# A change to a kernel

A Trainium2 kernel in Tile for eight cores. Each change is traced through the code before it is run; then its result is given, and at the end why.

## The inputs

From the reference program:

~~~python
kernel_name = 'mk_prb_d1_jaxref_r8_d83dfd'
_drawn_inputs = setup_float32
def setup_float32(seed: int=0):
    np.random.seed(seed)
    _w = jnp.asarray
    def _L0_attn_setup():
        import jax, jax.numpy as jnp
        import numpy as np
        H = 32
        G = 8
        D = 128
        HID = 512
        THETA = 10000.0
        def _rope(x, pos):
            half = D // 2
            inv_freq = 1.0 / THETA ** (jnp.arange(0, half, dtype=jnp.float32) / half)
            ang = pos[:, None].astype(jnp.float32) * inv_freq[None, :]
            cos = jnp.cos(ang)[None, None]
            sin = jnp.sin(ang)[None, None]
            x1, x2 = (x[..., :half], x[..., half:])
            return jnp.concatenate([x1 * cos - x2 * sin, x1 * sin + x2 * cos], axis=-1)
        key = jax.random.key(0)
        ks = jax.random.split(key, 9)
        s = 0.02
        return {'hidden_states': jax.random.normal(ks[0], (1, 256, HID), jnp.float32), 'Wq': jax.random.normal(ks[1], (HID, H * D), jnp.float32) * s, 'bq': jnp.zeros((H * D,), jnp.float32), 'Wk': jax.random.normal(ks[2], (HID, G * D), jnp.float32) * s, 'bk': jnp.zeros((G * D,), jnp.float32), 'Wv': jax.random.normal(ks[3], (HID, G * D), jnp.float32) * s, 'bv': jnp.zeros((G * D,), jnp.float32), 'Wo': jax.random.normal(ks[4], (H * D, HID), jnp.float32) * s, 'bo': jnp.zeros((HID,), jnp.float32)}
    _L0_attn_in = _L0_attn_setup()
    def _L0_ffn_setup():
        import jax, jax.numpy as jnp
        import numpy as np
        ALPHA = 32
        R = 16
        SCALING = ALPHA / R
        key = jax.random.key(0)
        k1, k2, k3, k4 = jax.random.split(key, 4)
        B_, S, D = (4, 256, 512)
        H, r, O = (8, R, 512)
        x = jax.random.normal(k1, (B_, S, D), dtype=jnp.float32)
        A = jax.random.normal(k2, (H, r, D), dtype=jnp.float32) * 0.02
        Bm = jax.random.normal(k3, (H, O, r), dtype=jnp.float32) * 0.02
        Wr = jax.random.normal(k4, (H, D), dtype=jnp.float32) * 0.02
        br = jnp.zeros((H,), dtype=jnp.float32)
        return {'x': x, 'A': A, 'B': Bm, 'Wr': Wr, 'br': br}
    _L0_ffn_in = _L0_ffn_setup()
    _d = {'L0_attn_hidden_states': _L0_attn_in['hidden_states'], 'L0_attn_Wq': _L0_attn_in['Wq'], 'L0_attn_bq': _L0_attn_in['bq'], 'L0_attn_Wk': _L0_attn_in['Wk'], 'L0_attn_bk': _L0_attn_in['bk'], 'L0_attn_Wv': _L0_attn_in['Wv'], 'L0_attn_bv': _L0_attn_in['bv'], 'L0_attn_Wo': _L0_attn_in['Wo'], 'L0_attn_bo': _L0_attn_in['bo'], 'L0_ffn_A': _L0_ffn_in['A'], 'L0_ffn_B': _L0_ffn_in['B'], 'L0_ffn_Wr': _L0_ffn_in['Wr'], 'L0_ffn_br': _L0_ffn_in['br']}
    _x0 = _d['L0_attn_hidden_states']
    _d['L0_attn_hidden_states'] = jax.random.normal(jax.random.fold_in(jax.random.key(0), 1), (1, 1024, 512), dtype=_x0.dtype)
    del _x0
    return _d
def setup_float32(seed=0):
    import zlib
    import numpy as np
    out = dict(_drawn_inputs(seed))
    spreads = {'L0_attn_bq': (0.0, 0.8),
     'L0_attn_bk': (0.0, 0.8),
     'L0_attn_bv': (0.0, 0.1),
     'L0_attn_bo': (0.0, 0.1),
     'L0_ffn_br': (0.0, 0.1)}
    factors = {'L0_attn_Wq': 6.127, 'L0_attn_Wk': 5.973}
    for name, (base, spread) in spreads.items():
        noise = np.random.default_rng([zlib.crc32(name.encode()), seed]).standard_normal(out[name].shape)
        drawn = base * np.exp(spread * noise) if base else spread * noise
        out[name] = jnp.asarray(drawn.astype(out[name].dtype))
    for name, factor in factors.items():
        out[name] = (out[name] * factor).astype(out[name].dtype)
    return out
def setup_inputs():
    return {k: jnp.asarray(v).astype(jnp.bfloat16) for k, v in setup_float32(0).items()}
~~~

## The kernel

This version passes the check below.

~~~python
import numpy as np
import ml_dtypes
from concourse import mybir, bass
F32 = mybir.dt.float32
BF = mybir.dt.bfloat16
ACT = mybir.ActivationFunctionType
ALU = mybir.AluOpType
AX = mybir.AxisListType
ALL = ("core_a", "core_b", "hbm")
GROUPS = [list(range(8))]
S = 1024
HID = 512
D = 128
H = 4
KT = HID // 128
NT = S // 128
CW = HID // 8
EPS = 1e-5
SAFE_LO = 1e-30
SAFE_HI = 1e30
MASKED = -3.0e38
def input_shard_spec():
    return {
        "L0_attn_Wq": (None, ALL),
        "L0_attn_bq": (ALL,),
        "L0_attn_Wk": (None, ALL),
        "L0_attn_bk": (ALL,),
        "L0_attn_Wv": (None, ALL),
        "L0_attn_bv": (ALL,),
        "L0_attn_Wo": (ALL, None),
        "L0_attn_bo": (ALL,),
        "L0_ffn_B": (None, ALL, None),
    }
def _tables():
    half = D // 2
    inv = (1.0 / 10000.0 ** (np.arange(half, dtype=np.float32) / half)).astype(np.float32)
    ang = inv[:, None] * np.arange(S, dtype=np.float32)[None, :]
    c, s = np.cos(ang), np.sin(ang)
    cos = np.concatenate([c, c], 0)
    sin = np.concatenate([s, -s], 0)
    return cos.astype(ml_dtypes.bfloat16), sin.astype(ml_dtypes.bfloat16)
def _consts():
    ident = np.eye(128, dtype=np.float32)
    return ident.astype(ml_dtypes.bfloat16)
def kernel(tc, ins, outs):
    nc = tc.nc
    x = ins["L0_attn_hidden_states"]
    out = outs[0]
    cos_np, sin_np = _tables()
    cos_d = nc.inline_tensor(cos_np, name="rope_cos")
    sin_d = nc.inline_tensor(sin_np, name="rope_sin")
    const_d = nc.inline_tensor(_consts(), name="pe_consts")
    pid = nc.sync.partition_id()
    with (
        tc.sbuf_pool(name="w", bufs=1) as wp,
        tc.sbuf_pool(name="st", bufs=2) as sp,
        tc.sbuf_pool(name="pp", bufs=24) as pp,
        tc.psum_pool(name="ps", bufs=3) as ps,
        tc.psum_pool(name="pm", bufs=3) as pm,
        tc.psum_pool(name="pc", bufs=1) as pc,
    ):
        warm = wp.tile([128, HID], BF, name="warm")
        nc.gpsimd.memset(warm[:], 0.0)
        epsc = wp.tile([128, 1], F32, name="epsc")
        nc.gpsimd.memset(epsc[:], EPS)
        wact = wp.tile([128, 1], F32, name="wact")
        nc.scalar.activation(wact[:], epsc[:], ACT.Abs_reciprocal_sqrt)
        v1 = wp.tile([128, NT, D + 1], BF, name="v1")
        nc.gpsimd.memset(v1[:, :, D:D + 1], 1.0)
        wps = ps.tile([128, HID], F32, name="wps", tag="s")
        def keep_warm(n):
            for _ in range(n):
                nc.tensor.matmul(wps[:], lhsT=warm[:, 0:128], rhs=warm[:], start=True, stop=True)
        cst = wp.tile([128, 128], BF, name="cst")
        ident = cst[:, 0:128]
        wk = wp.tile([128, KT, D], BF, name="wk")
        wv = wp.tile([128, KT, D], BF, name="wv")
        wq = wp.tile([128, KT, H * D], BF, name="wq")
        wo = wp.tile([128, H, HID], BF, name="wo")
        cos = wp.tile([128, S], BF, name="cos")
        sin = wp.tile([128, S], BF, name="sin")
        braw = wp.tile([8, D], BF, name="braw")
        xp = [wp.tile([128, 2, HID], BF, name=f"x{c}") for c in range(2)]
        xu = wp.tile([64, HID], BF, name="xu")
        xv2 = x[0].rearrange("(c t p) f -> c p t f", t=2, p=128)
        wqv = ins["L0_attn_Wq"][:, :].rearrange("(k p) n -> p k n", p=128)
        xo = wp.tile([128, NT, CW], BF, name="xo")
        a_raw = wp.tile([128, HID], BF, name="a_raw")
        wr_raw = wp.tile([8, HID], BF, name="wr_raw")
        b_raw = wp.tile([CW, 8, 16], BF, name="b_raw")
        bob = wp.tile([128, CW], BF, name="bob")
        brb = wp.tile([128, 8], BF, name="brb")
        def early_loads():
            nc.sync.dma_start(out=xp[0][:, 0], in_=xv2[0, :, 0])
            nc.scalar.dma_start(out=cst[:], in_=const_d[:, :])
            nc.sync.dma_start(out=xp[0][:, 1], in_=xv2[0, :, 1])
            nc.scalar.dma_start(out=wk[:], in_=ins["L0_attn_Wk"][:, :].rearrange("(k p) n -> p k n", p=128))
            nc.sync.dma_start(out=xp[1][:], in_=xv2[1])
            nc.sync.dma_start(out=wq[:, :, 0:256], in_=wqv[:, :, 0:256])
            nc.sync.dma_start(out=wq[:, :, 256:512], in_=wqv[:, :, 256:512])
            nc.gpsimd.dma_start(out=braw[4:5, :], in_=ins["L0_attn_bk"][:].rearrange("(h d) -> h d", d=D))
            nc.gpsimd.dma_start(out=braw[0:4, :], in_=ins["L0_attn_bq"][:].rearrange("(h d) -> h d", d=D))
            nc.gpsimd.dma_start(out=bvraw[:], in_=ins["L0_attn_bv"][:].rearrange("(h d) -> h d", d=D))
            nc.gpsimd.dma_start(out=a_raw[:], in_=ins["L0_ffn_A"][:, :, :].rearrange("h r d -> (h r) d"))
            nc.sync.dma_start(out=xu[:], in_=x[0, bass.ds(pid * 64 + 512, 64), :])
            nc.sync.dma_start(out=wv[:], in_=ins["L0_attn_Wv"][:, :].rearrange("(k p) n -> p k n", p=128))
            nc.sync.dma_start(out=cos[:], in_=cos_d[:, :])
            nc.sync.dma_start(out=sin[:], in_=sin_d[:, :])
        def late_loads():
            nc.sync.dma_start(out=wo[:], in_=ins["L0_attn_Wo"][:, :].rearrange("(h p) n -> p h n", p=128))
            nc.sync.dma_start(out=wr_raw[:], in_=ins["L0_ffn_Wr"][:, :])
            nc.sync.dma_start(out=b_raw[:], in_=ins["L0_ffn_B"][:, :, :].rearrange("h o r -> o h r"))
            nc.sync.dma_start(out=xo[:], in_=x[0].rearrange("(i p) f -> p i f", p=128)[:, :, bass.ds(pid * CW, CW)])
            nc.sync.dma_start(out=bob[:], in_=ins["L0_attn_bo"][:].partition_broadcast(128))
            nc.sync.dma_start(out=brb[:], in_=ins["L0_ffn_br"][:].partition_broadcast(128))
        bcol = wp.tile([128, 8], F32, name="bcol")
        bvcol = wp.tile([128, 1], F32, name="bvcol")
        bvraw = wp.tile([1, D], BF, name="bvraw")
        def bias_columns():
            bt = pm.tile([128, 8], BF, name="bt", tag="m")
            nc.tensor.transpose(bt[:, 0:5], braw[0:5, :], ident[0:5, 0:5])
            nc.scalar.activation(bcol[:, 0:5], bt[:, 0:5], ACT.Copy)
        def value_bias():
            bt = pm.tile([128, 8], BF, name="bt", tag="m")
            nc.tensor.transpose(bt[:, 0:1], bvraw[:], ident[0:1, 0:1])
            nc.vector.tensor_copy(bvcol[:], bt[:, 0:1])
        xns = {}
        xt = lambda t: xu[:] if t == "u" else xp[t // 2][:, t % 2, :]
        rows = lambda t: slice(0, 64) if t == "u" else slice(0, 128)
        xnTa = wp.tile([128, KT, S], BF, name="xnT")
        xnT = [xnTa[:, :, c * 256:c * 256 + 256] for c in range(4)]
        qkT = [wp.tile([128, H + 1, 256], BF, name=f"qkT{c}") for c in range(4)]
        lns = {}
        def bn(t):
            st = sp.tile([128, 6], F32, name="bst", tag="bst", bufs=5)
            nc.vector.bn_stats(st[rows(t)], xt(t))
            lns[t] = [st]
        def aggr(t):
            mv = sp.tile([128, 2], F32, name="mv", tag="mv", bufs=5)
            nc.vector.bn_aggr(mv[rows(t)], lns[t][0][rows(t)])
            rs = sp.tile([128, 1], F32, name="rs", tag="rs", bufs=5)
            nc.scalar.activation(rs[rows(t)], mv[rows(t), 1:2], ACT.Abs_reciprocal_sqrt, bias=epsc[rows(t)])
            lns[t] += [mv, rs]
        def norm(t):
            st, mv, rs = lns[t]
            xn = sp.tile([128, HID], BF, name="xn", tag="xn", bufs=5)
            nc.vector.tensor_scalar(xn[rows(t)], xt(t), mv[rows(t), 0:1], rs[rows(t)], op0=ALU.subtract, op1=ALU.mult)
            xns[t] = xn
        xuT = wp.tile([128, KT, 64], BF, name="xuT")
        def flip_upper():
            tp = pm.tile([128, KT, 64], BF, name="tu", tag="m")
            for k in range(KT):
                nc.tensor.transpose(tp[:, k, :], xns["u"][0:64, k * 128:(k + 1) * 128], ident[0:64, 0:64])
            nc.vector.tensor_copy(xuT[:], tp[:])
        def transpose_to(dst, xn, act=False, bank=None):
            if bank is None:
                tp = pm.tile([128, KT, 128], BF, name="tp", tag="m")
            else:
                tp = pc.tile([128, 2 * KT, 128], BF, name=f"tq{bank}", tag=f"c{bank}")[:, 0:KT]
            for k in range(KT):
                nc.tensor.transpose(tp[:, k, :], xn[:, k * 128:(k + 1) * 128], ident)
            if act:
                nc.scalar.activation(dst, tp[:], ACT.Copy)
            else:
                nc.vector.tensor_copy(dst, tp[:])
        def flip(t, xn, act):
            transpose_to(xnT[t // 2][:, :, (t % 2) * 128:(t % 2) * 128 + 128], xn, act, t % 2)
        groups = ((4, 0), (1, 2), (3,))
        rope_in = {}
        proj = {}
        def project_mm(c, gi, cols=slice(0, 256)):
            if c not in proj:
                proj[c] = [None] * 3, sp.tile([128, H + 1, 256], BF, name="qb", tag="qb", bufs=4)
            qs, qb = proj[c]
            if qs[gi] is None:
                if c == 3 and gi < 2:
                    qs[gi] = pc.tile([128, 2, 256], F32, name="q", tag=f"c{gi}")
                else:
                    qs[gi] = ps.tile([128, 2, 256], F32, name="q", tag="s")
            for n, u in enumerate(groups[gi]):
                w = wk if u == 4 else wq[:, :, u * D:(u + 1) * D]
                for k in range(KT):
                    nc.tensor.matmul(qs[gi][:, n, cols], lhsT=w[:, k, :], rhs=xnT[c][:, k, cols], start=k == 0, stop=k == KT - 1)
        def project_out_sb(c, gi):
            qs, qb = proj[c]
            for n, u in enumerate(groups[gi]):
                if c == 3 and gi > 0:
                    nc.vector.tensor_scalar(qb[:, u, :], qs[gi][:, n, :], bcol[:, u:u + 1], None, op0=ALU.add)
                else:
                    nc.scalar.activation(qb[:, u, :], qs[gi][:, n, :], ACT.Identity, bias=bcol[:, u:u + 1])
        def project_swap(c):
            qb = proj[c][1]
            sw = sp.tile([128, H + 1, 256], BF, name="sw", tag="sw", bufs=3)
            nc.sync.dma_start(out=sw[0:64], in_=qb[64:128])
            nc.sync.dma_start(out=sw[64:128], in_=qb[0:64])
            rope_in[c] = qb, sw
        def project(c, mid=None):
            for gi in range(3):
                project_mm(c, gi)
                project_out_sb(c, gi)
                if gi == 1 and mid:
                    mid()
            project_swap(c)
        def value_steps(c, act=False):
            vp = pm.tile([128, 2, D], F32, name="vp", tag="m")
            for a in range(2):
                for k in range(KT):
                    nc.tensor.matmul(vp[:, a], lhsT=xnT[c][:, k, a * 128:(a + 1) * 128], rhs=wv[:, k, :], start=k == 0, stop=k == KT - 1)
                if a == 0:
                    yield
            if act:
                nc.scalar.activation(v1[:, 2 * c:2 * c + 2, 0:D], vp[:], ACT.Copy)
            else:
                nc.vector.tensor_copy(v1[:, 2 * c:2 * c + 2, 0:D], vp[:])
        def value(c, act=False):
            for _ in value_steps(c, act):
                pass
        ropes = {}
        def rope_cos(c, eng):
            qb = proj[c][1]
            ra = sp.tile([128, H + 1, 256], BF, name="ra", tag="ra")
            eng.tensor_tensor(ra[:], qb[:], table(cos, c), op=ALU.mult)
            ropes[c] = ra
        rope_out = {}
        def rope_rb(c):
            rope_out[c] = sp.tile([128, H + 1, 256], BF, name="rb", tag="rb")
            nc.vector.tensor_tensor(rope_out[c][:], rope_in[c][1][:], table(sin, c), op=ALU.mult)
        def rope_add(c):
            nc.vector.tensor_tensor(qkT[c][:], ropes[c][:], rope_out[c][:], op=ALU.subtract)
        def rope_sin(c):
            rope_rb(c)
            rope_add(c)
        def table(t, c):
            return t[:, c * 256:c * 256 + 256].unsqueeze(1).to_broadcast([128, H + 1, 256])
        scale = 1.0 / float(np.sqrt(D))
        probs = {}
        rall = wp.tile([128, NT, 2, 2], F32, name="rall")
        def score(i, j):
            s = ps.tile([128, 512], F32, name="s", tag="s")
            nc.tensor.matmul(s[:], lhsT=qkT[j // 2][:, 4, (j % 2) * 128:(j % 2) * 128 + 128], rhs=qkT[i // 2][:, 0:4, (i % 2) * 128:(i % 2) * 128 + 128], start=True, stop=True)
            p = pp.tile([128, H, 128], BF, name="p", tag="p")
            nc.scalar.activation(p[:].rearrange("p h q -> p (h q)"), s[:], ACT.Exp, scale=scale)
            if j == i:
                nc.gpsimd.affine_select(out=p[:], in_=p[:], pattern=[[0, H], [1, 128]], base=0, channel_multiplier=-1, compare_op=ALU.is_ge, fill=0.0)
            probs[i, j] = p
        ctx = {}
        def pv(i, h, j):
            if h == 0 and j == 0:
                ctx[i] = [pc.tile([128, 2, 256], F32, name=f"c{b}", tag=f"c{b}")[:, :, 0:D + 1] for b in range(2)]
            if i == NT - 1 and h == 3 and j == 0:
                ctx["h3"] = ps.tile([128, 2, 256], F32, name="c3", tag="s")[:, 0, 0:D + 1]
            dst = ctx["h3"] if i == NT - 1 and h == 3 else ctx[i][h // 2][:, h % 2, :]
            nc.tensor.matmul(dst, lhsT=probs[i, j][:, h, :], rhs=v1[:, j, :], start=j == 0, stop=j == i)
        ctn = {}
        ctT = {}
        def normalise(i, b):
            c = ctx[i][b]
            r = rall[:, i, b]
            nc.vector.reciprocal(r, c[:, :, D])
            cn = sp.tile([128, 2, D], BF, name="cn", tag=f"cn{b}")
            nc.vector.tensor_tensor(cn[:], c[:, :, 0:D], r.unsqueeze(2).to_broadcast([128, 2, D]), op=ALU.mult)
            ctn[i, b] = cn
        def normalise_head(n):
            c = ctx[NT - 1][1][:, 0, :] if n == 0 else ctx["h3"]
            r = rall[:, NT - 1, 1, n:n + 1]
            nc.vector.reciprocal(r, c[:, D:D + 1])
            cn = sp.tile([128, D], BF, name="cnh", tag=f"cnh{n}")
            nc.vector.tensor_scalar(cn[:], c[:, 0:D], r, None, op0=ALU.mult)
            ctn["h", n] = cn
        def flip_head(n):
            tp = pm.tile([128, D], BF, name="ctp", tag="m")
            nc.tensor.transpose(tp[:], ctn["h", n][:], ident)
            ct = sp.tile([128, D], BF, name="cth", tag=f"cth{n}")
            nc.vector.tensor_scalar(ct[:], tp[:], bvcol[:], None, op0=ALU.add)
            ctT["h", n] = ct
        def flip_ctx(i, b):
            tp = pm.tile([128, 2, D], BF, name="ctp", tag="m")
            for n in range(2):
                nc.tensor.transpose(tp[:, n, :], ctn[i, b][:, n, :], ident)
            ct = sp.tile([128, 2, D], BF, name="ct", tag=f"ct{b}")
            nc.vector.tensor_scalar(ct[:], tp[:], bvcol[:], None, op0=ALU.add)
            ctT[i, b] = ct
        ops = {}
        def project_out(i, b):
            if b == 0:
                ops[i] = pm.tile([128, HID], F32, name="op", tag="m")
            for n in range(2):
                nc.tensor.matmul(ops[i][:], lhsT=ctT[i, b][:, n, :], rhs=wo[:, 2 * b + n, :], start=b == 0 and n == 0, stop=b == 1 and n == 1)
            if b == 1:
                part = sp.tile([128, HID], BF, name="part", tag="part", bufs=3)
                nc.scalar.activation(part[:], ops[i][:], ACT.Copy)
                send(i, part)
        xoT = wp.tile([128, KT, 128], BF, name="xoT")
        def ffn_rows():
            nc.sync.dma_start(out=xoT[:], in_=xnTa[:, :, bass.ds(pid * 128, 128)])
        xb = wp.tile([128, NT, CW], F32, name="xb")
        def ffn_a():
            nc.gpsimd.tensor_tensor(xb[:], xo[:], bob[:].unsqueeze(1).to_broadcast([128, NT, CW]), op=ALU.add)
            wt = pm.tile([128, KT, 8], BF, name="wt", tag="m")
            for k in range(KT):
                nc.tensor.transpose(wt[:, k, :], wr_raw[:, k * 128:(k + 1) * 128], ident[0:8, 0:8])
            wrT = wp.tile([128, KT, 8], BF, name="wrT")
            nc.vector.tensor_copy(wrT[:], wt[:])
            return wrT
        aT = wp.tile([128, KT, 128], BF, name="aT")
        def ffn_at():
            tp = pm.tile([128, KT, 128], BF, name="ta", tag="m")
            for k in range(KT):
                nc.tensor.transpose(tp[:, k, :], a_raw[:, k * 128:(k + 1) * 128], ident)
            return (tp,)
        def ffn_at_out(tp):
            nc.scalar.activation(aT[:], tp[:], ACT.Copy)
        def ffn_b():
            bt2 = pm.tile([128, CW], BF, name="bt2", tag="m")
            nc.tensor.transpose(bt2[:], b_raw[:].rearrange("p h r -> p (h r)"), ident[0:CW, 0:CW])
            bT = wp.tile([128, CW], BF, name="bT")
            nc.scalar.activation(bT[:], bt2[:], ACT.Copy)
            return bT
        def ffn_c(wrT):
            lo = pm.tile([128, 256], F32, name="lo", tag="m")
            for k in range(KT):
                nc.tensor.matmul(lo[:, 128:136], lhsT=xoT[:, k, :], rhs=wrT[:, k, :], start=k == 0, stop=k == KT - 1)
            for k in range(KT):
                nc.tensor.matmul(lo[:, 0:128], lhsT=xoT[:, k, :], rhs=aT[:, k, :], start=k == 0, stop=k == KT - 1)
            low = sp.tile([128, 136], F32, name="low", tag="low")
            nc.vector.tensor_copy(low[:], lo[:, 0:136])
            lg = sp.tile([128, 8], F32, name="lg", tag="lg")
            nc.vector.tensor_tensor(lg[:], low[:, 128:136], brb[:], op=ALU.add)
            mx = sp.tile([128, 1], F32, name="mx", tag="mx")
            nc.vector.tensor_reduce(mx[:], lg[:], AX.X, ALU.max, negate=True)
            ex = sp.tile([128, 8], F32, name="ex", tag="ex")
            sm = sp.tile([128, 1], F32, name="sm", tag="sm")
            nc.scalar.activation(ex[:], lg[:], ACT.Exp, bias=mx[:], accum_out=sm[:])
            return low, ex, sm
        def ffn_d(low, ex, sm):
            rc = sp.tile([128, 1], F32, name="rc", tag="rc")
            nc.vector.reciprocal(rc[:], sm[:])
            sc = sp.tile([128, 8], F32, name="sc", tag="sc")
            nc.vector.tensor_scalar(sc[:], ex[:], rc[:], 16.0, op0=ALU.mult, op1=ALU.mult)
            ls = sp.tile([128, 8, 16], BF, name="ls", tag="ls")
            nc.vector.tensor_tensor(ls[:], low[:, 0:128].rearrange("p (h r) -> p h r", h=8), sc[:].unsqueeze(2).to_broadcast([128, 8, 16]), op=ALU.mult)
            return ls
        recv = wp.tile([128, NT, 9, CW], BF, name="recv")
        spans = [(0, 3), (4, 5), (6, 6), (7, 7)]
        ow = [wp.tile([128, b - a + 1, CW], BF, name=f"o{n}") for n, (a, b) in enumerate(spans)]
        evs = [wp.tile([128, b - a + 1, 8, CW], BF, name=f"ev{n}") for n, (a, b) in enumerate(spans)]
        lsA = wp.tile([128, 8, 128], BF, name="lsA")
        votes = wp.tile([1, 8, NT * H], F32, name="votes")
        ones = wp.tile([128, 1], BF, name="ones")
        nc.gpsimd.memset(ones[:], 1.0)
        ov = out[0].rearrange("(i p) f -> p i f", p=128)
        with tc.collective(replica_groups=GROUPS, shared_outs=[recv[:, i, 0:8, :] for i in range(NT)] + [t[:] for t in evs + [lsA, votes]] + [xnTa[:, :, 512:1024]], sems=15) as cc:
            def exchange(src, dst, sem):
                inc = cc.remote_dma_broadcast_einops(dst, src, remote_sem=sem, rearrange="R p (S f) -> S p R f")
                cc.wait_inc(sem, inc, acquire=[dst])
            def send(i, part):
                exchange(part[:], recv[:, i, 0:8, :], cc.sems[i])
            def reduce(*tiles):
                for i in tiles:
                    n = next(n for n, (a, b) in enumerate(spans) if a <= i <= b)
                    with nc.allow_low_precision(reason="nine addends summed in float32, rounded once"):
                        nc.vector.tensor_reduce(ow[n][:, i - spans[n][0], :], recv[:, i].rearrange("p r f -> p f r"), AX.X, ALU.add)
            def allgather(src, dst, sem, pattern):
                inc = cc.remote_dma_broadcast_einops(dst[:], src, remote_sem=sem, repeat=pattern)
                cc.wait_inc(sem, inc, acquire=[dst[:]])
            def gather(n):
                allgather(ow[n][:], evs[n], cc.sems[9 + n], "R p i f -> S p i R f")
            def store(n):
                a, b = spans[n]
                nc.sync.dma_start(out=ov[:, a:b + 1, :], in_=evs[n][:].rearrange("p i r f -> p i (r f)"))
            def ffn_e(ls):
                lt = pm.tile([128, 128], BF, name="lt", tag="m")
                nc.tensor.transpose(lt[:], ls[:].rearrange("p h r -> p (h r)"), ident)
                lsT = wp.tile([128, 128], BF, name="lsT")
                nc.vector.tensor_copy(lsT[:], lt[:])
                allgather(lsT[:], lsA, cc.sems[8], "R p f -> S p R f")
            def ffn_f(bT):
                acc = pm.tile([128, NT, CW], F32, name="acc", tag="m")
                for i in range(NT):
                    nc.tensor.matmul(acc[:, i, :], lhsT=lsA[:, i, :], rhs=bT[:], start=True, stop=True)
                nc.vector.tensor_tensor(recv[:, :, 8, :], acc[:], xb[:], op=ALU.add)
            ffn = []
            hcol = [slice(0, 320), slice(320, 512)]
            extra = {}
            def attend(i):
                nxt = [(i + 2, i + 2)] + [(i + 2, j) for j in range(i + 2)] if i + 2 < NT else []
                pvs = [(h, j) for h in range(H) for j in range(i + 1)]
                half = len(pvs) // 2
                every = len(pvs) / max(len(nxt), 1)
                done = 0
                for n, (h, j) in enumerate(pvs):
                    while done < len(nxt) and n >= done * every:
                        score(*nxt[done])
                        done += 1
                    pv(i, h, j)
                    if n == half - 1:
                        normalise(i, 0)
                    if i < NT - 1 and n == len(pvs) - 1:
                        normalise(i, 1)
                    if i == NT - 1:
                        if n == 23:
                            normalise_head(0)
                        if n == 31:
                            normalise_head(1)
                        if n == 26:
                            flip_ctx(i, 0)
                        if n == 31:
                            flip_head(0)
                    if n == (half // 2 if i < 6 else half // 2 + 3):
                        flip_ctx(i - 1, 0)
                        flip_ctx(i - 1, 1)
                    if n == (half + half // 2 if i < NT - 1 else 23):
                        project_out(i - 1, 0)
                        project_out(i - 1, 1)
                    for f in extra.get((i, n * 8 // len(pvs)), ()) if n == 0 or n * 8 // len(pvs) != (n - 1) * 8 // len(pvs) else ():
                        f()
            with tc.manual_schedule():
                early_loads()
                keep_warm(5)
                bn(0)
                aggr(0)
                norm(0)
                bn(1)
                aggr(1)
                flip(0, xns[0], False)
                project_mm(0, 0, slice(0, 128))
                norm(1)
                flip(1, xns[1], True)
                for gi in range(1, 3):
                    project_mm(0, gi, slice(0, 128))
                bn(2)
                bn(3)
                aggr(2)
                aggr(3)
                norm(2)
                norm(3)
                bn("u")
                project_mm(0, 0, slice(128, 256))
                bias_columns()
                fa = ffn_at()
                project_out_sb(0, 0)
                flip(2, xns[2], False)
                aggr("u")
                project_mm(0, 1, slice(128, 256))
                project_out_sb(0, 1)
                flip(3, xns[3], False)
                norm("u")
                project_mm(0, 2, slice(128, 256))
                project_out_sb(0, 2)
                project_swap(0)
                value(0, True)
                ffn_at_out(*fa)
                project_mm(1, 0, slice(0, 128))
                flip_upper()
                project_mm(1, 0, slice(128, 256))
                project_out_sb(1, 0)
                allgather(xuT[:], xnTa[:, :, 512:1024].rearrange("p k (r c) -> p k r c", r=8), cc.sems[14], "R p k c -> S p k R c")
                rope_cos(0, nc.gpsimd)
                project_mm(1, 1)
                project_out_sb(1, 1)
                project_mm(1, 2)
                project_out_sb(1, 2)
                project_swap(1)
                value(1, True)
                value_bias()
                nc.scalar.activation(wact[:], epsc[:], ACT.Exp)
                late_loads()
                project_mm(2, 0)
                project_out_sb(2, 0)
                project_mm(2, 1)
                project_out_sb(2, 1)
                rope_sin(0)
                project_mm(2, 2)
                project_out_sb(2, 2)
                project_swap(2)
                rope_cos(1, nc.gpsimd)
                rope_cos(2, nc.gpsimd)
                value(2)
                rope_sin(1)
                project_mm(3, 0)
                project_out_sb(3, 0)
                score(0, 0)
                score(1, 1)
                score(1, 0)
                project_mm(3, 1)
                project_out_sb(3, 1)
                project_mm(3, 2)
                project_out_sb(3, 2)
                project_swap(3)
                ffn_rows()
                value(3)
                rope_rb(2)
                score(2, 2)
                score(2, 0)
                score(2, 1)
                for h in range(H):
                    pv(0, h, 0)
                    if h % 2:
                        normalise(0, h // 2)
                ffn.append(ffn_a())
                rope_add(2)
                extra[1, 2] = [lambda: rope_cos(3, nc.gpsimd)]
                extra[2, 2] = [lambda: ffn.append(ffn_b())]
                extra[2, 4] = [lambda: ffn.append(ffn_c(ffn[0]))]
                extra[2, 7] = [lambda: ffn.append(ffn_d(*ffn[2]))]
                extra[3, 1] = [lambda: rope_rb(3)]
                extra[3, 4] = [lambda: ffn_e(ffn[3])]
                extra[3, 6] = [lambda: rope_add(3)]
                extra[4, 5] = [lambda: ffn_f(ffn[1])]
                extra[5, 1] = [lambda: reduce(0, 1)]
                extra[5, 4] = [lambda: reduce(2, 3), lambda: gather(0), lambda: store(0)]
                extra[6, 4] = [lambda: reduce(4)]
                extra[7, 3] = [lambda: reduce(5), lambda: gather(1), lambda: store(1)]
                for i in range(1, 6):
                    attend(i)
                attend(6)
                attend(7)
                oph = [ps.tile([128, w], F32, name="oph", tag="s") for w in (320, 192)]
                cth = [ctT[7, 0][:, 0, :], ctT[7, 0][:, 1, :], ctT["h", 0][:]]
                for h in range(3):
                    if h == 2:
                        flip_head(1)
                    for n in range(2):
                        nc.tensor.matmul(oph[n][:], lhsT=cth[h], rhs=wo[:, h, hcol[n]], start=h == 0, stop=False)
                for n in range(2):
                    nc.tensor.matmul(oph[n][:], lhsT=ctT["h", 1][:], rhs=wo[:, 3, hcol[n]], start=False, stop=True)
                part7 = sp.tile([128, HID], BF, name="part7", tag="part7")
                nc.scalar.activation(part7[:, hcol[0]], oph[0][:], ACT.Copy)
                nc.vector.tensor_copy(part7[:, hcol[1]], oph[1][:])
                send(7, part7)
                reduce(6)
                inside = wp.tile([128, NT * H], F32, name="inside")
                rflat = rall[:].rearrange("p i b h -> p (i b h)")
                nc.vector.tensor_scalar(inside[:], rflat, SAFE_HI, None, op0=ALU.is_le)
                good = wp.tile([128, NT * H], BF, name="good")
                nc.vector.scalar_tensor_tensor(good[:], rflat, SAFE_LO, inside[:], op0=ALU.is_ge, op1=ALU.mult)
                total = pm.tile([1, NT * H], F32, name="total", tag="m")
                nc.tensor.matmul(total[:], lhsT=ones[:], rhs=good[:], start=True, stop=True)
                mine = wp.tile([1, NT * H], F32, name="mine")
                nc.scalar.activation(mine[:], total[:], ACT.Copy)
                allgather(mine[:], votes, cc.sems[13], "R p f -> S p R f")
                gather(2)
                reduce(7)
                gather(3)
                store(2)
                store(3)
                vsum = wp.tile([1, 1], F32, name="vsum")
                nc.vector.tensor_reduce(vsum[:], votes[:].rearrange("p r f -> p (r f)"), AX.X, ALU.add)
                bad = wp.tile([1, 1], mybir.dt.int32, name="bad")
                nc.vector.tensor_scalar(bad[:], vsum[:], 8.0 * 128 * NT * H - 0.5, None, op0=ALU.is_lt)
                flag = nc.values_load(bad[0:1, 0:1], min_val=0, max_val=1)
        with tc.If(flag != 0, preferred_fallthrough_block=False):
            partf = wp.tile([128, NT, HID], BF, name="partf")
            for i in range(NT):
                n = (i + 1) * 128
                opf = pc.tile([128, HID], F32, name="opf", tag="c1")
                for h in range(H):
                    sc = sp.tile([128, S], F32, name="sc_f", tag="sc_f")
                    for k0 in range(0, n, 256):
                        w = min(256, n - k0)
                        sf = ps.tile([128, 256], F32, name="sf", tag="s")
                        nc.tensor.matmul(sf[:, 0:w], lhsT=qkT[i // 2][:, h, (i % 2) * 128:(i % 2) * 128 + 128], rhs=qkT[k0 // 256][:, 4, 0:w], start=True, stop=True)
                        nc.scalar.activation(sc[:, k0:k0 + w], sf[:, 0:w], ACT.Copy)
                    nc.gpsimd.affine_select(out=sc[:, n - 128:n], in_=sc[:, n - 128:n], pattern=[[-1, 128]], base=0, channel_multiplier=1, compare_op=ALU.is_ge, fill=MASKED)
                    mxf = sp.tile([128, 1], F32, name="mxf", tag="mxf")
                    nc.vector.tensor_reduce(mxf[:], sc[:, 0:n], AX.X, ALU.max)
                    nc.vector.tensor_scalar(sc[:, 0:n], sc[:, 0:n], mxf[:], None, op0=ALU.subtract)
                    pf = sp.tile([128, S], BF, name="pf", tag="pf")
                    smf = sp.tile([128, 1], F32, name="smf", tag="smf")
                    nc.scalar.activation(pf[:, 0:n], sc[:, 0:n], ACT.Exp, scale=scale, accum_out=smf[:])
                    rcf = sp.tile([128, 1], F32, name="rcf", tag="rcf")
                    nc.vector.reciprocal(rcf[:], smf[:])
                    nc.vector.tensor_scalar(pf[:, 0:n], pf[:, 0:n], rcf[:], None, op0=ALU.mult)
                    cf = pc.tile([128, 128], F32, name="cf", tag="c0")
                    for j in range(i + 1):
                        tf = pm.tile([128, 128], BF, name="tf", tag="m")
                        nc.tensor.transpose(tf[:], pf[:, j * 128:j * 128 + 128], ident)
                        pt = sp.tile([128, 128], BF, name="pt", tag="pt")
                        nc.vector.tensor_copy(pt[:], tf[:])
                        nc.tensor.matmul(cf[:], lhsT=v1[:, j, 0:D], rhs=pt[:], start=j == 0, stop=j == i)
                    ctf = sp.tile([128, 128], BF, name="ctf", tag="ctf")
                    nc.vector.tensor_scalar(ctf[:], cf[:], bvcol[:], None, op0=ALU.add)
                    nc.tensor.matmul(opf[:], lhsT=ctf[:], rhs=wo[:, h, :], start=h == 0, stop=h == H - 1)
                nc.scalar.activation(partf[:, i, :], opf[:], ACT.Copy)
            recvf = wp.tile([128, NT, 8, CW], BF, name="recvf")
            evf = wp.tile([128, NT, 8, CW], BF, name="evf")
            with tc.collective(replica_groups=GROUPS, shared_outs=[recvf[:], evf[:]], sems=2) as cf2:
                inc = cf2.remote_dma_broadcast_einops(recvf[:], partf[:], remote_sem=cf2.sems[0], rearrange="R p i (S f) -> S p i R f")
                cf2.wait_inc(cf2.sems[0], inc, acquire=[recvf[:]])
                nc.vector.tensor_copy(recv[:, :, 0:8, :], recvf[:])
                of = wp.tile([128, NT, CW], BF, name="of")
                for i in range(NT):
                    with nc.allow_low_precision(reason="nine addends summed in float32, rounded once"):
                        nc.vector.tensor_reduce(of[:, i, :], recv[:, i].rearrange("p r f -> p f r"), AX.X, ALU.add)
                inc = cf2.remote_dma_broadcast_einops(evf[:], of[:], remote_sem=cf2.sems[1], repeat="R p i f -> S p i R f")
                cf2.wait_inc(cf2.sems[1], inc, acquire=[evf[:]])
                nc.sync.dma_start(out=ov[:, :, :], in_=evf[:].rearrange("p i r f -> p i (r f)"))
~~~

## The check

Each version is built for the chip and then run in the instruction-level simulator with its race detector on. The run must end, and the outputs must be finite and agree with the reference within bounds. A version can fail by a data race, a semaphore race, a deadlock, NaN or inf, wrong values, a read of memory that it has not written, or a refusal by the build. The simulator fills memory that was never written with NaN and refuses most reads of bytes that still belong to an earlier tile. Tile gives a tile its slot at its first write; tiles of one tag take their slots in the order in which the code first writes them, while other ready work may be reordered; a deadlock over slots is found when the kernel is built.

## Change 1, to the kernel above

~~~diff
--- before.py
+++ after.py
@@ -19,6 +19,7 @@
 SAFE_LO = 1e-30
 SAFE_HI = 1e30
 MASKED = -3.0e38
+LAST_BLOCK = 3
 def input_shard_spec():
     return {
         "L0_attn_Wq": (None, ALL),
@@ -55,6 +56,7 @@
         tc.sbuf_pool(name="w", bufs=1) as wp,
         tc.sbuf_pool(name="st", bufs=2) as sp,
         tc.sbuf_pool(name="pp", bufs=24) as pp,
+        tc.tile_pool(name="dp", bufs=2, space=bass.MemoryType.DRAM) as dp,
         tc.psum_pool(name="ps", bufs=3) as ps,
         tc.psum_pool(name="pm", bufs=3) as pm,
         tc.psum_pool(name="pc", bufs=1) as pc,
@@ -100,7 +102,7 @@
             nc.sync.dma_start(out=wq[:, :, 256:512], in_=wqv[:, :, 256:512])
             nc.gpsimd.dma_start(out=braw[4:5, :], in_=ins["L0_attn_bk"][:].rearrange("(h d) -> h d", d=D))
             nc.gpsimd.dma_start(out=braw[0:4, :], in_=ins["L0_attn_bq"][:].rearrange("(h d) -> h d", d=D))
-            nc.gpsimd.dma_start(out=bvraw[:], in_=ins["L0_attn_bv"][:].rearrange("(h d) -> h d", d=D))
+            nc.gpsimd.dma_start(out=bvb[:], in_=ins["L0_attn_bv"][:].partition_broadcast(128))
             nc.gpsimd.dma_start(out=a_raw[:], in_=ins["L0_ffn_A"][:, :, :].rearrange("h r d -> (h r) d"))
             nc.sync.dma_start(out=xu[:], in_=x[0, bass.ds(pid * 64 + 512, 64), :])
             nc.sync.dma_start(out=wv[:], in_=ins["L0_attn_Wv"][:, :].rearrange("(k p) n -> p k n", p=128))
@@ -114,16 +116,11 @@
             nc.sync.dma_start(out=bob[:], in_=ins["L0_attn_bo"][:].partition_broadcast(128))
             nc.sync.dma_start(out=brb[:], in_=ins["L0_ffn_br"][:].partition_broadcast(128))
         bcol = wp.tile([128, 8], F32, name="bcol")
-        bvcol = wp.tile([128, 1], F32, name="bvcol")
-        bvraw = wp.tile([1, D], BF, name="bvraw")
+        bvb = wp.tile([128, D], BF, name="bvb")
         def bias_columns():
             bt = pm.tile([128, 8], BF, name="bt", tag="m")
             nc.tensor.transpose(bt[:, 0:5], braw[0:5, :], ident[0:5, 0:5])
             nc.scalar.activation(bcol[:, 0:5], bt[:, 0:5], ACT.Copy)
-        def value_bias():
-            bt = pm.tile([128, 8], BF, name="bt", tag="m")
-            nc.tensor.transpose(bt[:, 0:1], bvraw[:], ident[0:1, 0:1])
-            nc.vector.tensor_copy(bvcol[:], bt[:, 0:1])
         xns = {}
         xt = lambda t: xu[:] if t == "u" else xp[t // 2][:, t % 2, :]
         rows = lambda t: slice(0, 64) if t == "u" else slice(0, 128)
@@ -201,19 +198,16 @@
                 if gi == 1 and mid:
                     mid()
             project_swap(c)
-        def value_steps(c, act=False):
+        def value_steps(c):
             vp = pm.tile([128, 2, D], F32, name="vp", tag="m")
             for a in range(2):
                 for k in range(KT):
                     nc.tensor.matmul(vp[:, a], lhsT=xnT[c][:, k, a * 128:(a + 1) * 128], rhs=wv[:, k, :], start=k == 0, stop=k == KT - 1)
                 if a == 0:
                     yield
-            if act:
-                nc.scalar.activation(v1[:, 2 * c:2 * c + 2, 0:D], vp[:], ACT.Copy)
-            else:
-                nc.vector.tensor_copy(v1[:, 2 * c:2 * c + 2, 0:D], vp[:])
-        def value(c, act=False):
-            for _ in value_steps(c, act):
+            nc.vector.tensor_tensor(v1[:, 2 * c:2 * c + 2, 0:D], vp[:], bvb[:].unsqueeze(1).to_broadcast([128, 2, D]), op=ALU.add)
+        def value(c):
+            for _ in value_steps(c):
                 pass
         ropes = {}
         def rope_cos(c, eng):
@@ -253,10 +247,31 @@
             nc.tensor.matmul(dst, lhsT=probs[i, j][:, h, :], rhs=v1[:, j, :], start=j == 0, stop=j == i)
         ctn = {}
         ctT = {}
+        def block_transpose(i):
+            tr = sp.tile([128, 4, 32, H], BF, name="tr", tag="tr")
+            nc.vector.transpose(tr[:].rearrange("p g c h -> p g h c"), ctn[i][:])
+            ct = sp.tile([128, 4, 32 * H], BF, name="ctb", tag="ctb", bufs=3)
+            scratch = dp.tile([4, 4, 32, 32 * H], BF, name="scratch", tag="scratch")
+            nc.sync.dma_start(out=scratch[:].rearrange("g a r f -> (a r) g f"), in_=tr[:].rearrange("p g c h -> p g (c h)"))
+            for g in range(4):
+                nc.sync.dma_start(out=ct[32 * g:32 * g + 32], in_=scratch[g].rearrange("a r f -> r a f"))
+            ctT[i] = ct[:].rearrange("p a (c h) -> p (a c) h", h=H)
         def normalise(i, b):
             c = ctx[i][b]
             r = rall[:, i, b]
             nc.vector.reciprocal(r, c[:, :, D])
+            if i <= LAST_BLOCK:
+                if b == 0:
+                    ctn[i] = sp.tile([128, 4, H, 32], BF, name="cnb", tag="cnb")
+                nc.vector.tensor_tensor(
+                    ctn[i][:, :, 2 * b:2 * b + 2, :].rearrange("p g h c -> p h g c"),
+                    c[:, :, 0:D].rearrange("p h (g c) -> p h g c", g=4),
+                    r.unsqueeze(2).unsqueeze(3).to_broadcast([128, 2, 4, 32]),
+                    op=ALU.mult,
+                )
+                if b == 1:
+                    block_transpose(i)
+                return
             cn = sp.tile([128, 2, D], BF, name="cn", tag=f"cn{b}")
             nc.vector.tensor_tensor(cn[:], c[:, :, 0:D], r.unsqueeze(2).to_broadcast([128, 2, D]), op=ALU.mult)
             ctn[i, b] = cn
@@ -271,21 +286,22 @@
             tp = pm.tile([128, D], BF, name="ctp", tag="m")
             nc.tensor.transpose(tp[:], ctn["h", n][:], ident)
             ct = sp.tile([128, D], BF, name="cth", tag=f"cth{n}")
-            nc.vector.tensor_scalar(ct[:], tp[:], bvcol[:], None, op0=ALU.add)
+            nc.vector.tensor_copy(ct[:], tp[:])
             ctT["h", n] = ct
         def flip_ctx(i, b):
             tp = pm.tile([128, 2, D], BF, name="ctp", tag="m")
             for n in range(2):
                 nc.tensor.transpose(tp[:, n, :], ctn[i, b][:, n, :], ident)
             ct = sp.tile([128, 2, D], BF, name="ct", tag=f"ct{b}")
-            nc.vector.tensor_scalar(ct[:], tp[:], bvcol[:], None, op0=ALU.add)
+            nc.vector.tensor_copy(ct[:], tp[:])
             ctT[i, b] = ct
         ops = {}
         def project_out(i, b):
             if b == 0:
                 ops[i] = pm.tile([128, HID], F32, name="op", tag="m")
             for n in range(2):
-                nc.tensor.matmul(ops[i][:], lhsT=ctT[i, b][:, n, :], rhs=wo[:, 2 * b + n, :], start=b == 0 and n == 0, stop=b == 1 and n == 1)
+                lhsT = ctT[i][:, :, 2 * b + n] if i <= LAST_BLOCK else ctT[i, b][:, n, :]
+                nc.tensor.matmul(ops[i][:], lhsT=lhsT, rhs=wo[:, 2 * b + n, :], start=b == 0 and n == 0, stop=b == 1 and n == 1)
             if b == 1:
                 part = sp.tile([128, HID], BF, name="part", tag="part", bufs=3)
                 nc.scalar.activation(part[:], ops[i][:], ACT.Copy)
@@ -386,7 +402,7 @@
                 nxt = [(i + 2, i + 2)] + [(i + 2, j) for j in range(i + 2)] if i + 2 < NT else []
                 pvs = [(h, j) for h in range(H) for j in range(i + 1)]
                 half = len(pvs) // 2
-                every = len(pvs) / max(len(nxt), 1)
+                every = len(pvs) / max(len(nxt), 1) if i > 1 else 1
                 done = 0
                 for n, (h, j) in enumerate(pvs):
                     while done < len(nxt) and n >= done * every:
@@ -406,12 +422,16 @@
                             flip_ctx(i, 0)
                         if n == 31:
                             flip_head(0)
-                    if n == (half // 2 if i < 6 else half // 2 + 3):
-                        flip_ctx(i - 1, 0)
-                        flip_ctx(i - 1, 1)
-                    if n == (half + half // 2 if i < NT - 1 else 23):
-                        project_out(i - 1, 0)
-                        project_out(i - 1, 1)
+                    if i - 1 > LAST_BLOCK:
+                        if n == half // 2 + 3:
+                            flip_ctx(i - 1, 0)
+                            flip_ctx(i - 1, 1)
+                        if n == (half + half // 2 if i < NT - 1 else 23):
+                            project_out(i - 1, 0)
+                            project_out(i - 1, 1)
+                    if 0 <= i - 2 <= LAST_BLOCK and n == len(pvs) - 2:
+                        project_out(i - 2, 0)
+                        project_out(i - 2, 1)
                     for f in extra.get((i, n * 8 // len(pvs)), ()) if n == 0 or n * 8 // len(pvs) != (n - 1) * 8 // len(pvs) else ():
                         f()
             with tc.manual_schedule():
@@ -448,7 +468,7 @@
                 project_mm(0, 2, slice(128, 256))
                 project_out_sb(0, 2)
                 project_swap(0)
-                value(0, True)
+                value(0)
                 ffn_at_out(*fa)
                 project_mm(1, 0, slice(0, 128))
                 flip_upper()
@@ -461,8 +481,7 @@
                 project_mm(1, 2)
                 project_out_sb(1, 2)
                 project_swap(1)
-                value(1, True)
-                value_bias()
+                value(1)
                 nc.scalar.activation(wact[:], epsc[:], ACT.Exp)
                 late_loads()
                 project_mm(2, 0)
@@ -508,8 +527,9 @@
                 extra[3, 6] = [lambda: rope_add(3)]
                 extra[4, 5] = [lambda: ffn_f(ffn[1])]
                 extra[5, 1] = [lambda: reduce(0, 1)]
-                extra[5, 4] = [lambda: reduce(2, 3), lambda: gather(0), lambda: store(0)]
-                extra[6, 4] = [lambda: reduce(4)]
+                extra[5, 4] = [lambda: reduce(2)]
+                extra[5, 7] = [lambda: reduce(3), lambda: gather(0), lambda: store(0)]
+                extra[6, 6] = [lambda: reduce(4)]
                 extra[7, 3] = [lambda: reduce(5), lambda: gather(1), lambda: store(1)]
                 for i in range(1, 6):
                     attend(i)
@@ -579,7 +599,7 @@
                         nc.vector.tensor_copy(pt[:], tf[:])
                         nc.tensor.matmul(cf[:], lhsT=v1[:, j, 0:D], rhs=pt[:], start=j == 0, stop=j == i)
                     ctf = sp.tile([128, 128], BF, name="ctf", tag="ctf")
-                    nc.vector.tensor_scalar(ctf[:], cf[:], bvcol[:], None, op0=ALU.add)
+                    nc.vector.tensor_copy(ctf[:], cf[:])
                     nc.tensor.matmul(opf[:], lhsT=ctf[:], rhs=wo[:, h, :], start=h == 0, stop=h == H - 1)
                 nc.scalar.activation(partf[:, i, :], opf[:], ACT.Copy)
             recvf = wp.tile([128, NT, 8, CW], BF, name="recvf")
~~~

### Trace

1. The hunks, in the diff's order.
- `LAST_BLOCK = 3` is a constant.
- A DRAM pool `dp` with `bufs=2` is added.
- The `bvraw` load becomes a broadcast load into `bvb` [128, 128]. `bvcol` and `value_bias()` go.
- `value_steps` adds `bvb` on VectorE and loses its ScalarE branch.
- `block_transpose` is new: tags `tr`, `ctb` (3 slots) and `scratch`.
- `normalise` writes `ctn[i]` (tag `cnb`) for i <= 3.
- `flip_head`, `flip_ctx` and the fallback's `ctf` become plain copies.
- `project_out` takes `ctT[i][:, :, 2 * b + n]` for i <= 3.
- `attend`: `every` becomes 1 for i = 1; flips run only for i - 1 > 3; `project_out(i - 2)` runs at `n == len(pvs) - 2`.
- `value` calls lose an argument and the call of `value_bias` goes.
- `extra`: reduce(2) at (5,4), reduce(3) with gather(0) and store(0) at (5,7), reduce(4) at (6,6).

2. Does moving the bias into `v1` keep the result? Column D of `v1` stays 1.0, so after division each context row is the weighted mean of V plus the bias, the same sum as before. The fallback's `pf` is normalised before its product with `v1`, so its plain copy matches too. `bvb` is filled by a gpsimd DMA in `early_loads()`, which is called after `bvb` is bound and before `value(0)`. The add has one PSUM input (`vp`) and one SBUF input, which the one-PSUM-input limit of VectorE permits.

3. Are the block transpose's indices right? VectorE transposes separate 32×32 blocks, as the Trainium skill's VectorE page says. With input [p, g, h, c], block (g, h) gives `tr[32a+r, g, c, h]` = context of token 32a+c, head h, feature 32g+r. The first DMA puts this in `scratch[g, a, r, (c h)]`. The second writes `ct[32g+r, a, (c h)]`. The view `p (a c) h` therefore has the feature on the partition and token 32a+c on the free axis. For head h, `lhsT` is [128, 128] with step 4 elements: the intended operand. SBUF partitions are walked in dim 0 alone on both DMAs. Whether the builder takes a strided output for this transpose is not shown.

4. Are the scratch hops ordered? Two DMAs on one queue are not ordered by the queue, as the skill's DMA page says. Here `scratch` is a tile, written and then read under that name, so Tile places the semaphore. The slots: `cnb` has two, and `ctn[i]` is dead once transposed. `ctb` has three, while `ct` of block i is used in attend(i + 2); at most blocks i, i + 1 and i + 2 are alive.

5. Space: `tr` 2 KiB, `cnb` 2 KiB and `ctb` 3 KiB per partition, some 7 KiB more. The large tiles sum to roughly 180 KiB of the 208 usable, so the margin is well above the growth.

6. Are the early scores ready for i = 1? `nxt` is (3,3), (3,0), (3,1), (3,2); these need `qkT[0]` and `qkT[1]`, which `rope_sin(0)` and `rope_sin(1)` wrote earlier. Four scores at n = 0 to 3 only come sooner.

7. Which block is projected where? attend(2) projects block 0 at n = 10 of 12. attend(3) projects block 1 at n = 14 of 16. attend(4) projects block 2 at n = 18 of 20. attend(5), with 24 entries, has half = 12: block 4 is flipped at n = 9 and projected at n = 18, and block 3 is projected at n = 22. attend(6) projects block 5; attend(7) block 6. Each send has its own semaphore `cc.sems[i]`, so sending 4 before 3 mixes no counts.

8. Are all sends written before their reductions? reduce(0, 1) runs at (5,1): blocks 0 and 1 were sent in attend(2) and attend(3). reduce(2) at (5,4): sent in attend(4). reduce(4) at (6,6): sent in attend(5). reduce(5) at (7,3): sent in attend(6). For reduce(3), the key (5,7) fires at the first n with n * 8 // 24 == 7: n = 20 gives 160 // 24 = 6, and n = 21 gives 168 // 24 = 7. It fires at n = 21. The send of block 3 is in `project_out(3, 1)`, at `n == len(pvs) - 2` = 22. The reduction is therefore one trip early.

9. Could anything close that gap? Inside `tc.manual_schedule()` the code is taken in the order written, and a dependency tracker that goes by program order can only see a read of `recv[:, 3]` followed by a later write. The read is `nc.vector.tensor_reduce(ow[n][:, i - spans[n][0], :], recv[:, i]...)`. The only writer of `recv[:, 3, 0:8, :]` before the fallback is `exchange` from `send(3, part)`, whose `cc.wait_inc(sem, inc, acquire=[dst])` also comes after the read. `ffn_f` at (4,5) writes only slot 8. `recv` has bufs=1 and its own name, so there is no older content. Eight of the nine addends for block 3 are bytes never written.

10. What follows at n = 21? `gather(0)` broadcasts `ow[0]` with that bad row, and `store(0)` puts it in rows 384 to 511 of the output. If the read itself is not stopped, NaN travels to the output. A peer's remote write may also meet the early read; whether the collective's ready signals order those two is not printed. The votes look only at `rall`, so the fallback is not triggered by this.

11. Weighing: the block transpose, the bias move and the slots trace correctly. The fault certain on every schedule is reduce(3) at n = 21 before the send at n = 22. The forecast is a failure on a read of never-written `recv[:, 3]`, with NaN as the other way it may be reported and a race with the later remote write as a weaker third.

Verdict before the run: it reads memory that it has not written, or goes out of bounds (chance of passing: 4 in 100).

### Result

The version read memory that it had not written, or went out of bounds.

~~~text
concourse.bass_interp.WorkerFailure: Worker process crashed during simulation: 2 (exit code 1), 7 (exit code 1), 8 (exit code 1)
Worker 2 raised RuntimeError: Attempt to read data for sbuf tensor recv_154 (id: 39) accessed memory that's partially uninitialized
(The other workers' errors are in this exception's `raised`, and on stderr.)
~~~

## Trying a fix

Steps 8 and 9 found it: the partially uninitialized `recv_154` is tile `recv`, whose block 3 `extra[5, 7]` reduces before `send(3, part)` is written. The repair must put that reduction, and `gather(0)` and `store(0)`, after attend(5).

~~~diff
--- before.py
+++ after.py
@@ -529,5 +529,5 @@
                 extra[5, 1] = [lambda: reduce(0, 1)]
                 extra[5, 4] = [lambda: reduce(2)]
-                extra[5, 7] = [lambda: reduce(3), lambda: gather(0), lambda: store(0)]
+                extra[6, 2] = [lambda: reduce(3), lambda: gather(0), lambda: store(0)]
                 extra[6, 6] = [lambda: reduce(4)]
                 extra[7, 3] = [lambda: reduce(5), lambda: gather(1), lambda: store(1)]
~~~

Key (6, 2) fires in attend(6) at n = 7, since 56 // 28 = 2, after `send(3, part)` was written in attend(5); the read then waits for the declared count. `reduce(4)` at n = 21 and `reduce(5)` in attend(7) also follow their sends. No space or count changes. The remaining risk is a fault the crash hid: the block transpose's strided output, the DRAM scratch hops or the rounding of the bias into `v1`. The traced indices make that small. Chance of passing: 88 in 100.

The patched version passed the check.

The run confirms that the order of `send(3, part)` before `reduce(3)` was the fault, and that nothing else fails the check; the patched version was not run on a chip. The patch cures it; `gather(0)` and `store(0)` now come in attend(6). "The repair must put" is too strong: projecting block 3 before n = 21 of attend(5) would also restore the order.

## Why change 1 failed

`cc.wait_inc` makes this core's later accesses of its `acquire=` buffers wait, not its earlier ones, so a read written before it is not held for the peers' data. That rule comes from the tools' settled behaviour; the order comes from the code.

Before the change, block 3 was sent in attend(4) at n = 15, well before `reduce(2, 3)` in attend(5). On a chip nothing would hold the early reduce, and `gather(0)` and `store(0)` would pass a bad row on.

The trace in hindsight. Steps 8 and 9 decided it: step 8 by running n by hand, step 9 by listing the writers of `recv[:, 3]`. Step 3 left open whether the builder takes the strided transpose output; the patched version keeps that line and passes, which settles it for the build and simulator only. Step 10 left open whether a peer's write could meet the early read; no run shows this. Step 9's program-order reading of `tc.manual_schedule()` rested on unprinted builder code; the message agrees with it.

To carry over. When a send or the reduction that consumes it is moved inside an unrolled schedule, compute both trip numbers for each block, since a `cc.wait_inc` does not guard this core's accesses of its `acquire=` buffers that are written before it.
